# Per-step preparation of the Mamba operands, and the start-up order of the first batch

A Trainium2 kernel in Tile, reviewed for correctness before it was run.

## The reference

~~~python
import numpy as np
import jax
import jax.numpy as jnp
def _softmax(x, axis=-1):
    return jax.nn.softmax(x, axis=axis)
def _gelu(x):
    return jax.nn.gelu(x, approximate=True)
def _silu(x):
    return jax.nn.silu(x)
def _sigmoid(x):
    return jax.nn.sigmoid(x)
def _layernorm(x, axis=-1, eps=1e-5):
    m = jnp.mean(x, axis=axis, keepdims=True)
    v = jnp.var(x, axis=axis, keepdims=True)
    return (x - m) / jnp.sqrt(v + eps)
def _scatter_add(tgt, idx, src, axis=0):
    return tgt.at[idx].add(src)
def _segment_sum(src, seg, n):
    return jax.ops.segment_sum(src, seg, n)
kernel_name = 'mk_conv_attn_hybrid_d2_conv_nchw384_cb52df'
def setup_inputs(seed: int = 0):
    np.random.seed(seed)
    _w = jnp.asarray
    def _rec_inputs():
        import jax
        import jax.numpy as jnp
        _gk = jax.random.key(seed)
        x = -0.0005963 + 1.001 * jax.random.normal(jax.random.fold_in(_gk, 1), (8, 384, 32, 32), jnp.float32)
        return x
    x = _rec_inputs()
    def _L0_conv_setup():
        import jax, jax.numpy as jnp
        import numpy as np
        D_STATE = 16
        D_CONV = 4
        def rmsnorm(x, w, eps=1e-06):
            return x * jax.lax.rsqrt(jnp.mean(x * x, axis=-1, keepdims=True) + eps) * w
        def silu(x):
            return x * jax.nn.sigmoid(x)
        def mamba(x, in_proj_w, conv1d_w, conv1d_b, x_proj_w, dt_proj_w, dt_proj_b, A_log, D_param, out_proj_w):
            B, L, C = x.shape
            dt_rank = dt_proj_w.shape[1]
            xz = jnp.einsum('blc,ec->ble', x, in_proj_w)
            u, z = jnp.split(xz, 2, axis=-1)
            uc = jax.lax.conv_general_dilated(u.transpose(0, 2, 1), conv1d_w[:, None, :], (1,), [(D_CONV - 1, 0)], dimension_numbers=('NCH', 'OIH', 'NCH'), feature_group_count=C)
            u = silu((uc + conv1d_b[None, :, None]).transpose(0, 2, 1))
            x_dbl = jnp.einsum('blc,ec->ble', u, x_proj_w)
            dt, Bm, Cm = jnp.split(x_dbl, [dt_rank, dt_rank + D_STATE], axis=-1)
            delta = jax.nn.softplus(jnp.einsum('blr,dr->bld', dt, dt_proj_w) + dt_proj_b)
            A = -jnp.exp(A_log)
            deltaA = jnp.exp(delta[..., None] * A)
            deltaBu = (delta * u)[..., None] * Bm[:, :, None, :]
            def step(h, inp):
                dA, dBu, c = inp
                h = dA * h + dBu
                return (h, jnp.einsum('bdn,bn->bd', h, c))
            h0 = jnp.zeros((B, C, D_STATE), x.dtype)
            _, ys = jax.lax.scan(step, h0, (deltaA.transpose(1, 0, 2, 3), deltaBu.transpose(1, 0, 2, 3), Cm.transpose(1, 0, 2)))
            y = ys.transpose(1, 0, 2) + u * D_param
            y = y * silu(z)
            return jnp.einsum('bld,od->blo', y, out_proj_w)
        key = jax.random.key(seed)
        ks = jax.random.split(key, 10)
        B, C, H, W = (8, 384, 32, 32)
        dt_rank = 24
        s = 0.02
        f32 = jnp.float32
        return {'x': jax.random.normal(ks[0], (B, C, H, W), f32), 'norm_w': jnp.ones((C,), f32), 'in_proj_w': jax.random.normal(ks[1], (2 * C, C), f32) * s, 'conv1d_w': jax.random.normal(ks[2], (C, D_CONV), f32) * 0.2, 'conv1d_b': jnp.zeros((C,), f32), 'x_proj_w': jax.random.normal(ks[3], (dt_rank + 2 * D_STATE, C), f32) * s, 'dt_proj_w': jax.random.normal(ks[4], (C, dt_rank), f32) * 0.1, 'dt_proj_b': jax.random.uniform(ks[5], (C,), f32, -4.0, -2.0), 'A_log': jnp.log(jnp.tile(jnp.arange(1, D_STATE + 1, dtype=f32), (C, 1))), 'D_param': jnp.ones((C,), f32), 'out_proj_w': jax.random.normal(ks[6], (C, C), f32) * s, 'scale_mod': jnp.full((1,), 0.25, f32), 'dw_w': jax.random.normal(ks[7], (C, 3, 3), f32) * 0.1, 'dw_b': jnp.zeros((C,), f32), 'res_scale': jnp.full((1,), 0.5, f32)}
    _L0_conv_all = _L0_conv_setup()
    _L0_conv_in = {k: v for k, v in _L0_conv_all.items() if k in ('norm_w', 'in_proj_w', 'conv1d_w', 'conv1d_b', 'x_proj_w', 'dt_proj_w', 'dt_proj_b', 'A_log', 'D_param', 'out_proj_w', 'scale_mod', 'dw_w', 'dw_b', 'res_scale', )}
    del _L0_conv_all
    def _L1_attn_setup():
        import jax, jax.numpy as jnp
        import numpy as np
        B, T, D, K = (8, 2048, 384, 64)
        def _rope(x):
            k = x.shape[-1]
            t = x.shape[-2]
            inv_freq = 1.0 / 10000.0 ** (jnp.arange(0, k, 2, dtype=jnp.float32) / k)
            ang = jnp.arange(t, dtype=jnp.float32)[:, None] * inv_freq
            cos = jnp.repeat(jnp.cos(ang), 2, axis=-1)
            sin = jnp.repeat(jnp.sin(ang), 2, axis=-1)
            x1 = x[..., ::2]
            x2 = x[..., 1::2]
            x_rot = jnp.stack([-x2, x1], axis=-1).reshape(x.shape)
            return x * cos + x_rot * sin
        key = jax.random.key(seed)
        k1, k2, k3, k4 = jax.random.split(key, 4)
        return {'x': jax.random.normal(k1, (B, T, D), dtype=jnp.float32), 'Wq': jax.random.normal(k2, (D, K), dtype=jnp.float32) * 0.02, 'Wk': jax.random.normal(k3, (D, K), dtype=jnp.float32) * 0.02, 'Wv': jax.random.normal(k4, (D, D), dtype=jnp.float32) * 0.02}
    _L1_attn_all = _L1_attn_setup()
    _L1_attn_in = {k: v for k, v in _L1_attn_all.items() if k in ('Wq', 'Wk', 'Wv', )}
    del _L1_attn_all
    def _L1_ffn_setup():
        import jax, jax.numpy as jnp
        import numpy as np
        D_MODEL = 384
        D_FF = 1536
        key = jax.random.key(seed)
        k_x, k1, k2, k3, k4 = jax.random.split(key, 5)
        std = 0.02
        return {'x': jax.random.normal(k_x, (16, 2048, D_MODEL), dtype=jnp.float32), 'c_fc_1': std * jax.random.normal(k1, (1536, 32), dtype=jnp.float32), 'c_fc_2': std * jax.random.normal(k2, (1, 12), dtype=jnp.float32), 'c_proj_1': std * jax.random.normal(k3, (32, 1536), dtype=jnp.float32), 'c_proj_2': std * jax.random.normal(k4, (12, 1), dtype=jnp.float32)}
    _L1_ffn_all = _L1_ffn_setup()
    _L1_ffn_in = {k: v for k, v in _L1_ffn_all.items() if k in ('c_fc_1', 'c_fc_2', 'c_proj_1', 'c_proj_2', )}
    del _L1_ffn_all
    return {
        "x": x,
        "L0_conv_norm_w": _L0_conv_in["norm_w"],
        "L0_conv_in_proj_w": _L0_conv_in["in_proj_w"],
        "L0_conv_conv1d_w": _L0_conv_in["conv1d_w"],
        "L0_conv_conv1d_b": _L0_conv_in["conv1d_b"],
        "L0_conv_x_proj_w": _L0_conv_in["x_proj_w"],
        "L0_conv_dt_proj_w": _L0_conv_in["dt_proj_w"],
        "L0_conv_dt_proj_b": _L0_conv_in["dt_proj_b"],
        "L0_conv_A_log": _L0_conv_in["A_log"],
        "L0_conv_D_param": _L0_conv_in["D_param"],
        "L0_conv_out_proj_w": _L0_conv_in["out_proj_w"],
        "L0_conv_scale_mod": _L0_conv_in["scale_mod"],
        "L0_conv_dw_w": _L0_conv_in["dw_w"],
        "L0_conv_dw_b": _L0_conv_in["dw_b"],
        "L0_conv_res_scale": _L0_conv_in["res_scale"],
        "L1_attn_Wq": _L1_attn_in["Wq"],
        "L1_attn_Wk": _L1_attn_in["Wk"],
        "L1_attn_Wv": _L1_attn_in["Wv"],
        "L1_ffn_c_fc_1": _L1_ffn_in["c_fc_1"],
        "L1_ffn_c_fc_2": _L1_ffn_in["c_fc_2"],
        "L1_ffn_c_proj_1": _L1_ffn_in["c_proj_1"],
        "L1_ffn_c_proj_2": _L1_ffn_in["c_proj_2"],
    }
def reference(x, L0_conv_norm_w, L0_conv_in_proj_w, L0_conv_conv1d_w, L0_conv_conv1d_b, L0_conv_x_proj_w, L0_conv_dt_proj_w, L0_conv_dt_proj_b, L0_conv_A_log, L0_conv_D_param, L0_conv_out_proj_w, L0_conv_scale_mod, L0_conv_dw_w, L0_conv_dw_b, L0_conv_res_scale, L1_attn_Wq, L1_attn_Wk, L1_attn_Wv, L1_ffn_c_fc_1, L1_ffn_c_fc_2, L1_ffn_c_proj_1, L1_ffn_c_proj_2):
    import jax
    import jax.numpy as jnp
    def _L0_conv_ref(x, norm_w, in_proj_w, conv1d_w, conv1d_b, x_proj_w, dt_proj_w, dt_proj_b, A_log, D_param, out_proj_w, scale_mod, dw_w, dw_b, res_scale):
        import jax, jax.numpy as jnp
        import numpy as np
        D_STATE = 16
        D_CONV = 4
        def rmsnorm(x, w, eps=1e-06):
            return x * jax.lax.rsqrt(jnp.mean(x * x, axis=-1, keepdims=True) + eps) * w
        def silu(x):
            return x * jax.nn.sigmoid(x)
        def mamba(x, in_proj_w, conv1d_w, conv1d_b, x_proj_w, dt_proj_w, dt_proj_b, A_log, D_param, out_proj_w):
            B, L, C = x.shape
            dt_rank = dt_proj_w.shape[1]
            xz = jnp.einsum('blc,ec->ble', x, in_proj_w)
            u, z = jnp.split(xz, 2, axis=-1)
            uc = jax.lax.conv_general_dilated(u.transpose(0, 2, 1), conv1d_w[:, None, :], (1,), [(D_CONV - 1, 0)], dimension_numbers=('NCH', 'OIH', 'NCH'), feature_group_count=C)
            u = silu((uc + conv1d_b[None, :, None]).transpose(0, 2, 1))
            x_dbl = jnp.einsum('blc,ec->ble', u, x_proj_w)
            dt, Bm, Cm = jnp.split(x_dbl, [dt_rank, dt_rank + D_STATE], axis=-1)
            delta = jax.nn.softplus(jnp.einsum('blr,dr->bld', dt, dt_proj_w) + dt_proj_b)
            A = -jnp.exp(A_log)
            deltaA = jnp.exp(delta[..., None] * A)
            deltaBu = (delta * u)[..., None] * Bm[:, :, None, :]
            def step(h, inp):
                dA, dBu, c = inp
                h = dA * h + dBu
                return (h, jnp.einsum('bdn,bn->bd', h, c))
            h0 = jnp.zeros((B, C, D_STATE), x.dtype)
            _, ys = jax.lax.scan(step, h0, (deltaA.transpose(1, 0, 2, 3), deltaBu.transpose(1, 0, 2, 3), Cm.transpose(1, 0, 2)))
            y = ys.transpose(1, 0, 2) + u * D_param
            y = y * silu(z)
            return jnp.einsum('bld,od->blo', y, out_proj_w)
        B, C, H, W = x.shape
        x_cl = x.transpose(0, 2, 3, 1)
        xn_cl = rmsnorm(x_cl, norm_w)
        x_norm = xn_cl.transpose(0, 3, 1, 2)
        x_flat = xn_cl.reshape(B, H * W, C)
        mparams = (in_proj_w, conv1d_w, conv1d_b, x_proj_w, dt_proj_w, dt_proj_b, A_log, D_param, out_proj_w)
        fwd = mamba(x_flat, *mparams)
        bwd = jnp.flip(mamba(jnp.flip(x_flat, axis=1), *mparams), axis=1)
        g = (fwd + bwd) * scale_mod
        global_feat = g.reshape(B, H, W, C).transpose(0, 3, 1, 2)
        conv = jax.lax.conv_general_dilated(x_norm, dw_w[:, None, :, :], (1, 1), [(1, 1), (1, 1)], dimension_numbers=('NCHW', 'OIHW', 'NCHW'), feature_group_count=C)
        local_feat = jax.nn.sigmoid(conv + dw_b[None, :, None, None]) * x_norm
        return x + res_scale * (global_feat + local_feat)
    def _L1_attn_ref(x, Wq, Wk, Wv):
        import jax, jax.numpy as jnp
        import numpy as np
        B, T, D, K = (8, 2048, 384, 64)
        def _rope(x):
            k = x.shape[-1]
            t = x.shape[-2]
            inv_freq = 1.0 / 10000.0 ** (jnp.arange(0, k, 2, dtype=jnp.float32) / k)
            ang = jnp.arange(t, dtype=jnp.float32)[:, None] * inv_freq
            cos = jnp.repeat(jnp.cos(ang), 2, axis=-1)
            sin = jnp.repeat(jnp.sin(ang), 2, axis=-1)
            x1 = x[..., ::2]
            x2 = x[..., 1::2]
            x_rot = jnp.stack([-x2, x1], axis=-1).reshape(x.shape)
            return x * cos + x_rot * sin
        q = _rope(x @ Wq)
        k = _rope(x @ Wk)
        v = x @ Wv
        scores = jnp.einsum('btk,bsk->bts', q, k) / K ** 0.5
        t = x.shape[1]
        causal = jnp.tril(jnp.ones((t, t), dtype=bool))
        scores = jnp.where(causal, scores, -jnp.inf)
        w = jax.nn.softmax(scores, axis=-1)
        return jnp.einsum('bts,bsd->btd', w, v)
    def _L1_ffn_ref(x, c_fc_1, c_fc_2, c_proj_1, c_proj_2):
        import jax, jax.numpy as jnp
        import numpy as np
        D_MODEL = 384
        D_FF = 1536
        w_fc = jnp.kron(c_fc_1, c_fc_2)
        w_proj = jnp.kron(c_proj_1, c_proj_2)
        h = x @ w_fc.T
        h = jax.nn.gelu(h, approximate=False)
        out = h @ w_proj.T
        return out
    def _gn(v, G=32, eps=1e-5):
        B_, C_, H_, W_ = v.shape
        g = v.reshape(B_, G, C_ // G, H_, W_)
        m = jnp.mean(g, axis=(2, 3, 4), keepdims=True)
        s = jnp.var(g, axis=(2, 3, 4), keepdims=True)
        return ((g - m) / jnp.sqrt(s + eps)).reshape(v.shape)
    def _ln_c(v, eps=1e-6):
        m = jnp.mean(v, axis=1, keepdims=True)
        s = jnp.var(v, axis=1, keepdims=True)
        return (v - m) / jnp.sqrt(s + eps)
    def _ln_t(v, eps=1e-5):
        m = jnp.mean(v, axis=-1, keepdims=True)
        s = jnp.var(v, axis=-1, keepdims=True)
        return (v - m) / jnp.sqrt(s + eps)
    def _to_tokens(v):
        B_, C_, H_, W_ = v.shape
        return v.reshape(B_, C_, H_ * W_).transpose(0, 2, 1)
    def _from_tokens(t, like):
        B_, C_, H_, W_ = like.shape
        return t.transpose(0, 2, 1).reshape(B_, C_, H_, W_)
    x = _L0_conv_ref(x, L0_conv_norm_w, L0_conv_in_proj_w, L0_conv_conv1d_w, L0_conv_conv1d_b, L0_conv_x_proj_w, L0_conv_dt_proj_w, L0_conv_dt_proj_b, L0_conv_A_log, L0_conv_D_param, L0_conv_out_proj_w, L0_conv_scale_mod, L0_conv_dw_w, L0_conv_dw_b, L0_conv_res_scale)
    t = _to_tokens(x)
    t = t + _L1_attn_ref(_ln_t(t), L1_attn_Wq, L1_attn_Wk, L1_attn_Wv)
    t = t + _L1_ffn_ref(_ln_t(t), L1_ffn_c_fc_1, L1_ffn_c_fc_2, L1_ffn_c_proj_1, L1_ffn_c_proj_2)
    x = _from_tokens(t, x)
    return x
~~~

## The kernel before

This version produced NaN or inf:

~~~text
NonfiniteError: up_0_102 has 192 nan elements, 0.2912621359223301%
~~~

Parts that the change does not touch are left out, as marked.

~~~python
import math
from contextlib import ExitStack
import concourse.bass as bass
import concourse.tile as tile
from concourse import mybir
from concourse._compat import with_exitstack
from concourse.masks import make_causal_mask, make_identity
F32 = mybir.dt.float32
AF = mybir.ActivationFunctionType
ALU = mybir.AluOpType
AX = mybir.AxisListType
P = 128
HB = 512
STEPS = [(1, 1), (1, 0), (0, 0), (0, 1)]
POOL_C = (1, 4, 7)
TMP, SIDE = 5, 4
REPS = 4
RUSH = 3.0
START, LATER = -40.0, -8.0
class _Op:
    __slots__ = (
        "eng", "call", "args", "kw", "due", "rush", "seq", "cost", "tail", "bytes", "table", "batch", "tiles", "rank",
# ... lines 23 to 31 left out
class Plan:
    SETS = {
# ... lines 34 to 36 left out
    SWITCH = 1.3
    LOOSE = ("w", "tmp", "side")
    HURRY = 16.0
    PATIENCE = 3.0
    HOP = 0.15
    RATE = 260e3
    LAND = 2.2
    AHEAD = 9.0
    FAR = 1 << 24
# ... lines 46 to 58 left out
    def tile(self, pool, shape, tag, bufs=1):
        if tag not in self.slots:
            self.slots[tag] = [
                pool.tile(shape, F32, tag=f"{tag}{i}", name=f"{tag}_{i}") for i in range(bufs)
# ... lines 63 to 76 left out
    def add(self, eng, call, method, args, kw):
# ... lines 78 to 111 left out
        self.ops.append(op)
    def spread(self, gen, a, e):
        marks = [len(self.ops)]
        for _ in gen:
# ... lines 116 to 171 left out
    def order(self):
# ... lines 173 to 195 left out
        def closed(name):
# ... lines 197 to 204 left out
            return True
        def at(op):
            t = op.ready
            for name in op.tiles:
# ... lines 209 to 219 left out
        while len(started) < total:
# ... lines 221 to 256 left out
            for name in op.tiles:
                users[name] -= 1
                last[name] = max(last.get(name, 0.0), done)
                if not users[name]:
                    free[tag_of[name]].append((last[name], self.slot[name]))
            for o in op.succ:
                o.left -= 1
                o.ready = max(o.ready, end if o.eng == e and not op.bytes else done)
                if not o.left:
                    cand[o.eng].append(o)
        self.started = started
        return [op for _, op in started]
    def issue(self):
        table = None
        with self.tc.manual_schedule():
            for op in self.order():
                if op.table is not None and op.table != table:
                    table = op.table
                    self.nc.scalar.preload_act_table_set(table)
# ... lines 276 to 298 left out
):
    nc = tc.nc
    NB, C, H, W = x.shape
    L = H * W
    NC = C // P
    NS = a_log.shape[1]
    R = dt_wT.shape[0]
    NX = xp_wT.shape[1]
    NJ = cp1T.shape[1]
    NI = C // NJ
    NF = cp1T.shape[0] // P
    NG = P // NJ
    CG = 16
    NE = P // CG
    SG = NS // NE
    NQ = 4
    NU = C // (NQ * CG)
    NT = HB // P
    HR = HB // W
    const = ctx.enter_context(tc.tile_pool(name="const", bufs=1))
    l0 = ctx.enter_context(tc.tile_pool(name="l0", bufs=1))
    l1 = ctx.enter_context(tc.tile_pool(name="l1", bufs=1))
    dram = ctx.enter_context(tc.tile_pool(name="dram", bufs=1, space=bass.MemoryType.DRAM))
    ps_y = ctx.enter_context(tc.tile_pool(name="ps_y", bufs=1, space=bass.MemoryType.PSUM))
    ps_b = ctx.enter_context(tc.tile_pool(name="ps_b", bufs=1, space=bass.MemoryType.PSUM))
    ps_w = ctx.enter_context(tc.tile_pool(name="ps_w", bufs=1, space=bass.MemoryType.PSUM))
    rota = ["w"]
    def bank():
        rota.append(rota.pop(0))
        if rota[-1] == "w":
            return plan.tile(ps_w, [P, HB], "w", 2)
        return plan.tile(ps_b, [P, HB], rota[-1])
# ... lines 331 to 333 left out
    ident = const.tile([P, P], F32, name="ident")
    make_identity(nc, ident)
    ones = const.tile([P, P], F32, name="ones")
    nc.vector.memset(ones, 1.0)
    eps = const.tile([P, 2], F32, name="eps")
    nc.vector.memset(eps[:, 0:1], 1e-6)
    nc.vector.memset(eps[:, 1:2], 1e-5)
    cmask = const.tile([P, P], F32, name="cmask")
    make_causal_mask(nc, cmask, -1e30)
    def weight(shape, nm):
        return plan.tile(const, shape, nm)
    def load(src, shape, nm, eng=plan.sync):
        t = weight(shape, nm)
        eng.dma_start(t, src)
        return t
    plan.due = START
    vec = load(vecs, [P, 5, NC], "vec")
    v_norm, v_cb, v_dtb, v_d, v_dwb = (vec[:, i] for i in range(5))
    plan.due = START + 0.2
    win = load(in_wT[:, :C].rearrange("(cc p) e -> p cc e", p=P), [P, NC, C], "win")
    xp = plan.tile(l0, [P, HB], "tmp", TMP)[:, : NC * NX].rearrange("p (cc e) -> p cc e", cc=NC)
    plan.sync.dma_start(xp, xp_wT.rearrange("(cc p) e -> p cc e", p=P))
    HP = P // 2
    dtw = weight([HP + R, C], "dtw")
    for d in range(2):
        plan.sync.dma_start(dtw[d * HP : d * HP + R], dt_wT)
    xps = weight([P, NC, HP], "xps")
    plan.vector.memset(xps, 0.0)
    plan.vector.tensor_copy(xps[:, :, :R], xp[:, :, :R])
# ... lines 363 to 369 left out
    KT = conv1d_w.shape[1]
    BC = P // KT
    cw = weight([P, 2, C // BC], "cw")
    taps = conv1d_w.rearrange("(i c) k -> c k i", c=BC)
    for k in range(KT):
        plan.gpsimd.dma_start(cw[k::KT, 0], taps[:, k])
        plan.gpsimd.dma_start(cw[k::KT, 1], taps[:, KT - 1 - k])
    same = weight([P, BC], "same")
    plan.vector.reduce_sum(same, ident.rearrange("p (c k) -> p c k", k=KT), axis=AX.X)
    cwt = weight([P, 2, C // BC, BC], "cwt")
    for d in (1, 0):
        for i in range(C // BC):
            plan.vector.tensor_scalar_mul(cwt[:, d, i], same, cw[:, d, i : i + 1])
    UP = KT - 1
    up = plan.tile(dram, [C, L + 2 * UP], "up")
    WP = W + 1
    XP = 1 + (H + 2) * WP
    xq = plan.tile(dram, [C, XP], "xq")
    none = weight([P, NC, WP + 1], "none")
    plan.vector.memset(none, 0.0)
    for to, at, n in ((up, 0, UP), (up, L + UP, UP), (xq, 0, WP + 1), (xq, XP - WP, WP)):
        plan.gpsimd.dma_start(
            to[:, at : at + n].rearrange("(cc p) t -> p cc t", p=P), none[:, :, :n]
        )
    nega = weight([P, C // CG, SG], "nega")
    logs = a_log.rearrange("(j c q) n -> j q c n", c=CG, q=NQ)
    for j in range(C // CG // NQ):
        for q in range(NQ):
            for g in range(SG):
                plan.gpsimd.dma_start(
                    nega[:, j * NQ + q, g : g + 1], logs[j, q, :, g * NE : (g + 1) * NE]
                )
    negf = nega.rearrange("p j g -> p (j g)")
    plan.scalar.activation(negf, negf, AF.Exp)
    plan.vector.tensor_scalar_mul(negf, negf, -1.0)
    ddiag = weight([P, NC, P], "ddiag")
    turn = "p (r q) -> p q r"
    for cc in range(NC):
        plan.gpsimd.tensor_scalar(
            ddiag[:, cc].rearrange("p (q r) -> p q r", q=NQ), ident.rearrange(turn, q=NQ),
            v_d[:, cc : cc + 1], None, ALU.mult,
        )
    held = weight([P, CG], "held")
    plan.vector.reduce_sum(held, ident.rearrange("p (c n) -> p c n", n=NE), axis=AX.X)
    sel = weight([P, 2, 2 * CG], "sel")
    plan.vector.memset(sel, 0.0)
# ... lines 416 to 426 left out
    KW = dw_w.shape[2]
# ... lines 428 to 432 left out
    plan.vector.reduce_sum(
        alike, ident[: KW * BC, : KW * BC].rearrange("p (c k) -> p c k", k=KW), axis=AX.X
    )
    cit = weight([KW * BC, KW, C // BC, BC], "cit")
# ... lines 437 to 439 left out
    raw = plan.tile(l0, [P, NQ, HB], "hs", 5).rearrange("p q t -> p (q t)")[:, : NC * C]
# ... lines 441 to 443 left out
    for cc in range(NC):
        for m in range(NC):
            cols = slice(m * P, (m + 1) * P)
            plan.gpsimd.tensor_copy(
                wz[:, cc, cols].rearrange("p (q r) -> p q r", q=NQ),
                raw[:, cc, cols].rearrange(turn, q=NQ),
# ... lines 450 to 464 left out
    K = wq.shape[1]
    for nm, w in (("wqs", wq), ("wks", wk)):
# ... lines 467 to 469 left out
        for cc in range(NC):
            plan.vector.tensor_scalar_mul(pairs[:, cc, 1, :, 0], pairs[:, cc, 0, :, 1], -1.0)
            plan.vector.tensor_copy(pairs[:, cc, 1, :, 1], pairs[:, cc, 0, :, 0])
        qk.append(t)
    wqs, wks = qk
    sscale = 1.0 / K**0.5
    fold = weight([P, P], "fold")
    for i in range(2):
        plan.vector.tensor_add(fold[:, i * K : (i + 1) * K], ident[:, :K], ident[:, K:])
    every = weight([P, NJ], "every")
    plan.vector.tensor_add(every, ident[:, :NJ], ident[:, NJ : 2 * NJ])
    for g in range(2, NG):
        plan.vector.tensor_add(every, every, ident[:, g * NJ : (g + 1) * NJ])
    emat = weight([P, NJ, NI], "emat")
    plan.vector.tensor_mul(
# ... lines 485 to 491 left out
    def tmp():
        return plan.tile(l0, [P, HB], "tmp", TMP)
# ... lines 494 to 500 left out
    def norm_in(b, h):
        xt = load_x(b, h)
        yield
        if b not in xn_t:
            xn_t[b] = plan.tile(l0, [P, NC, H, WP], "xn")
# ... lines 506 to 519 left out
        plan.vector.memset(padded[:, :, :, W:], 0.0)
        at = 1 + (h * HR + 1) * WP
        for cc in range(NC):
            plan.sync.dma_start(
                xq[cc * P : (cc + 1) * P, at : at + HR * WP],
                padded[:, cc].rearrange("p r w -> p (r w)"),
            )
        yield
        for m in range(NC):
            pu = bank()
# ... lines 530 to 535 left out
            u = tmp()
            plan.scalar.copy(u, pu)
            plan.sync.dma_start(up[m * P : (m + 1) * P, UP + h * HB : UP + (h + 1) * HB], u)
            yield
    sg_t = {}
    def conv(b, h):
        for cc in range(NC):
            rep = []
            for i in range(P // BC):
                rep.append(reps()[: KW * BC, : (HR + KW - 1) * WP])
                row = xq[cc * P + i * BC : cc * P + (i + 1) * BC]
                src = bass.AP(
                    row.tensor, row.offset + h * HR * WP,
                    [row.ap[0], (1, KW), (1, (HR + KW - 1) * WP - 1)],
                )
                plan.sync.dma_start(rep[-1][:, : (HR + KW - 1) * WP - 1], src)
            yield
            pc = bank()
            for r in range(KW):
                for i in range(P // BC):
                    img = rep[i].rearrange("p (r w) -> p r w", w=WP)
                    plan.tensor.matmul(
                        pc[i * BC : (i + 1) * BC].rearrange("p (r w) -> p r w", w=W),
                        cit[:, r, cc * (P // BC) + i], img[:, r : r + HR, :W],
                        start=r == 0, stop=r == KW - 1, skip_group_check=True,
                    )
            sg = sg_t[b, h, cc] = tmp()
            plan.scalar.activation(sg, pc, AF.Identity, bias=v_dwb[:, cc : cc + 1])
            yield
    lx_t, zs_t = {}, {}
    def local(b, h):
        cols = slice(h * HB, (h + 1) * HB)
        lx = lx_t[b, h] = plan.tile(dram, [C, HB], "lx", 4)
        for cc in range(NC):
# ... lines 570 to 573 left out
            sgi = sg.rearrange("p (r w) -> p r w", w=W)
            plan.gpsimd.tensor_mul(sgi, sgi, xn_of(b, h)[:, cc])
            plan.gpsimd.tensor_add(xt, xt, sg)
            plan.sync.dma_start(lx[cc * P : (cc + 1) * P], xt)
            yield
    def gate(b, h):
        z = z_t[b, h] = plan.tile(l0, [P, NC, HB], "uc", 2)
        for m in range(NC):
            pz = bank()
            for cc in range(NC):
# ... lines 584 to 587 left out
                )
            plan.scalar.copy(z[:, m], pz)
            yield
    def keep_gate(b, h):
        zs = zs_t[b, h] = plan.tile(dram, [P, NC, HB], "zs", 4)
        plan.sync.dma_start(zs, z_t[b, h])
    uc_t, prep_t = {}, {}
    def reps():
        return plan.tile(l0, [P, (HR + KW - 1) * WP], "rep", REPS)
    def conv_tokens(b, h, dirs):
        a, e = (0 if 0 in dirs else UP), HB + (UP if 1 in dirs else 0)
        for d in dirs:
            uc_t[b, STEPS.index((d, h))] = plan.tile(l0, [P, NC, HB], "uc", 2)
        for cc in range(NC):
            rep = []
            for i in range(P // BC):
                rep.append(reps())
                row = up[cc * P + i * BC : cc * P + (i + 1) * BC]
                src = bass.AP(
                    row.tensor, row.offset + h * HB + a, [row.ap[0], (1, KT), (1, e - a)]
                )
                plan.sync.dma_start(rep[i][:, a:e], src)
            yield
            for d in dirs:
                pc = bank()
                for i in range(P // BC):
                    plan.tensor.matmul(
                        pc[i * BC : (i + 1) * BC], cwt[:, d, cc * (P // BC) + i],
                        rep[i][:, d * UP : d * UP + HB],
                        start=True, stop=True, skip_group_check=True,
                    )
                plan.scalar.activation(
                    uc_t[b, STEPS.index((d, h))][:, cc], pc, AF.Identity,
                    bias=v_cb[:, cc : cc + 1],
                )
            yield
    ud_t = {}
    def prepare(b, h, together=True):
        steps = [STEPS.index((d, h)) for d in (1, 0)]
        px = bank()
        for cc in range(NC):
            for i, si in enumerate(steps):
                plan.tensor.matmul(
                    px[i * HP : (i + 1) * HP], xps[:, cc], uc_t[b, si][:, cc],
                    start=cc == 0, stop=cc == NC - 1, skip_group_check=True,
                )
        xd = plan.tile(l0, [P, HB], "xd")
        plan.scalar.copy(xd, px)
        kept = []
        for i, si in enumerate(steps):
            bd = plan.tile(dram, [2 * NS, HB], "bd", 8)
            plan.sync.dma_start(bd, xd[i * HP + R : i * HP + NX])
            kept.append(
                [plan.tile(dram, [NC * 2 * CG, NQ * HB], nm, 8) for nm in ("dd", "db")]
            )
            prep_t[b, si] = (bd, *kept[i])
        yield
        def rates(i, cc):
            pd = bank()
            plan.tensor.matmul(
                pd, dtw[i * HP : i * HP + R, cc * P : (cc + 1) * P], xd[i * HP : i * HP + R],
                start=True, stop=True,
            )
            return pd
        def store(i, cc, pd):
            sp, dl = tmp(), tmp()
            bias = v_dtb[:, cc : cc + 1]
            plan.scalar.activation(sp, pd, AF.Abs, bias=bias)
            plan.scalar.activation(dl, pd, AF.Relu, bias=bias)
            plan.scalar.activation(sp, sp, AF.Exp, scale=-1.0)
            plan.scalar.activation(sp, sp, AF.Ln, bias=ones[:, 0:1])
            plan.gpsimd.tensor_add(dl, dl, sp)
            plan.gpsimd.tensor_mul(sp, uc_t[b, steps[i]][:, cc], dl)
            for kd, t in zip(kept[i], (dl, sp)):
                rows = kd[cc * 2 * CG : (cc + 1) * 2 * CG]
                plan.sync.dma_start(rows.rearrange("r (q t) -> (r q) t", q=NQ), t)
        if together:
            for cc in range(NC):
                pds = [rates(i, cc) for i in range(2)]
                for i in range(2):
                    store(i, cc, pds[i])
                yield
        else:
            for i in range(2):
                for cc in range(NC):
                    store(i, cc, rates(i, cc))
                yield
        ud = ud_t[b, h] = plan.tile(dram, [C, HB], "ud", 4)
        u2 = uc_t[b, steps[0]]
        for cc in range(NC):
            plan.gpsimd.tensor_add(u2[:, cc], u2[:, cc], uc_t[b, steps[1]][:, cc])
            plan.sync.dma_start(ud[cc * P : (cc + 1) * P], u2[:, cc])
        yield
    y_t = {}
    def side():
        return plan.tile(l0, [P, HB], "side", SIDE)
    def scan(b, si):
        d, h = STEPS[si]
        bd, dd, db = prep_t[b, si]
        ud = ud_t[b, h]
        save, restore = si in (0, 2), si in (1, 3)
        n_u = NU * SG
        t0 = (4 * b + si) * n_u
        br = []
        for g in range(SG):
            plan.due = t0 + g - 4.0
            br.append(plan.tile(l0, [P, HB], "br", 3))
            plan.sync.dma_start(
                br[g], bd[g:NS:SG].unsqueeze(0).to_broadcast([CG, NE, HB])
            )
        plan.due = t0 - 1.5
        cr = plan.tile(l0, [P, SG, HB], "cr")
        rows = bd[NS:].rearrange("(n g) t -> n (g t)", g=SG)
        plan.sync.dma_start(
            cr.rearrange("p g t -> p (g t)"),
            rows.unsqueeze(0).to_broadcast([CG, NE, SG * HB]),
        )
        cb = []
        for g in range(SG):
            plan.due = t0 + g - 0.3
            cb.append(plan.tile(ps_b, [P, HB], "cb", SG))
            plan.scalar.copy(cb[g], cr[:, g])
        for k in range(n_u):
            q, g = divmod(k, SG)
            cc, part = divmod(q, 2)
            t = t0 + k
            if g == 0:
                rows = slice(q * CG, (q + 1) * CG)
                wide = [CG, NE, NQ * HB]
                plan.due = t - 3.6
                du = plan.tile(l0, [P, NQ, HB], "hs", 5)
                plan.sync.dma_start(
                    du.rearrange("p q t -> p (q t)"), db[rows].unsqueeze(1).to_broadcast(wide)
                )
                plan.due = t - 3.4
                dl = []
                for i in range(NQ):
                    dl.append(plan.tile(l0, [P, HB], "dl", 5))
                    plan.sync.dma_start(
                        dl[-1],
                        dd[rows, i * HB : (i + 1) * HB].unsqueeze(1).to_broadcast([CG, NE, HB]),
                    )
                if part == 0:
                    plan.due = t - 2.0
                    ut = side()
                    plan.sync.dma_start(
                        ut, y_t[b, h, cc] if si >= 2 else ud[cc * P : (cc + 1) * P]
                    )
                    plan.due, plan.rush = t + 0.5, RUSH
                    y = plan.tile(ps_y, [P, HB], "y")
                    plan.tensor.matmul(y, ident if si >= 2 else ddiag[:, cc], ut, start=True,
                                       stop=False, skip_group_check=True)
                    plan.rush = 0.0
            plan.due = t - 1.5
            hs = du if g == SG - 1 else plan.tile(l0, [P, NQ, HB], "hs", 5)
            plan.gpsimd.tensor_mul(hs, du, br[g].unsqueeze(1).to_broadcast([P, NQ, HB]))
            for i in range(NQ):
                j = (2 * cc + part) * NQ + i
                plan.due = t + (-0.8, -0.6, -0.4, 0.01)[i]
                da = plan.tile(ps_b, [P, HB], "da", 3)
                plan.scalar.activation(da, dl[i], AF.Exp, scale=nega[:, j, g : g + 1])
                plan.due = t + 0.18 * i
                o, a = hs[:, i], da
                if d:
                    o, a = o[:, ::-1], a[:, ::-1]
                init = carry[:, k, i : i + 1] if restore else 0.0
                plan.vector.tensor_tensor_scan(o, a, o, init, ALU.mult, ALU.add)
            if save:
                plan.due, plan.rush = t + 0.6, RUSH
                plan.scalar.copy(carry[:, k], hs[:, :, 0 if d else HB - 1])
                plan.rush = 0.0
            plan.due = t + 0.7
            if k in POOL_C:
                plan.gpsimd.tensor_mul(hs, hs, cr[:, g].unsqueeze(1).to_broadcast([P, NQ, HB]))
            else:
                plan.vector.tensor_mul(hs, hs, cb[g].unsqueeze(1).to_broadcast([P, NQ, HB]))
            plan.due, plan.rush = t + 1.2, RUSH
            done = part == 1 and g == SG - 1
            for i in range(NQ):
                plan.tensor.matmul(
                    y[i * 2 * CG : (i + 1) * 2 * CG], sel[:, part], hs[:, i],
                    start=False, stop=done, skip_group_check=True,
                )
            plan.rush = 0.0
            if done:
                if si < 2:
                    plan.due, plan.rush = t + 1.25, RUSH
                    ys = side()
                    plan.scalar.copy(ys, y)
                    plan.rush = 0.0
                    y_t[b, h, cc] = plan.tile(dram, [P, HB], "yd", 8)
                    plan.sync.dma_start(y_t[b, h, cc], ys)
                else:
                    plan.due = t - 1.0
                    if cc == 0:
                        yz_t[b, h] = []
                    yz = side()
                    yz_t[b, h].append(yz)
                    plan.sync.dma_start(yz, zs_t[b, h][:, cc])
                    plan.due, plan.rush = t + 1.25, RUSH
# ... lines 788 to 790 left out
    def project(b, h, t1):
        yz = yz_t[b, h]
        lx = []
        for cc in range(NC):
            lx.append(tmp())
            plan.sync.dma_start(lx[cc], lx_t[b, h][cc * P : (cc + 1) * P])
        yield
        for i in range(NT):
            cols = slice(i * P, (i + 1) * P)
            po = bank()
            for cc in range(NC):
                plan.tensor.matmul(
                    po[:, :C], yz[cc][:, cols], wout[:, cc], start=cc == 0, stop=False,
                    skip_group_check=True,
                )
            for cc in range(NC):
                plan.tensor.matmul(
                    po[:, cc * P : (cc + 1) * P], lx[cc][:, cols], ident,
                    start=False, stop=cc == NC - 1, is_transpose=True, skip_group_check=True,
                )
            plan.scalar.copy(t1[:, h * NT + i], po[:, :C])
            yield
    def token_norm(t1, ti0):
        mv = plan.tile(l1, [P, NT, 2], "mv")
        for i in range(NT):
            st = plan.tile(l1, [P, nc.vector.BN_STATS_DIM], "st", 2)
            plan.vector.bn_stats(st, t1[:, ti0 + i])
            plan.vector.bn_aggr(mv[:, i], st)
        nrm = plan.tile(l1, [P, 2, NT], "nrm", 2)
        plan.scalar.activation(nrm[:, 0], mv[:, :, 1], AF.Ln, bias=eps[:, 1:2])
        plan.scalar.activation(nrm[:, 0], nrm[:, 0], AF.Exp, scale=-0.5)
        plan.gpsimd.tensor_scalar_mul(nrm[:, 1], mv[:, :, 0], -1.0)
        plan.gpsimd.tensor_mul(nrm[:, 1], nrm[:, 1], nrm[:, 0])
        return nrm
    def normed(t1, ti0, nrm, i):
        xt = plan.tile(l1, [P, C], "xt", 2)
# ... lines 827 to 832 left out
    def attention(b, hh, t1):
        if b not in kv_t:
            kv_t[b] = (
                plan.tile(l1, [P, L], "k"),
                plan.tile(l1, [P, L // P, C], "v"),
# ... lines 838 to 840 left out
        nrm = token_norm(t1, hh * NT)
        yield
        xT = plan.tile(l1, [P, NF, HB // 2], "gl").rearrange("p f t -> p (f t)")
        xT = xT[:, : NC * HB].rearrange("p (cc t) -> p cc t", cc=NC)
        for i in range(NT):
            xt = normed(t1, hh * NT, nrm, i)
            pt = bank()
            for cc in range(NC):
                plan.tensor.transpose(
                    pt[:, cc * P : (cc + 1) * P], xt[:, cc * P : (cc + 1) * P], ident
                )
            plan.scalar.copy(
                xT[:, :, i * P : (i + 1) * P],
                pt[:, :C].rearrange("p (cc t) -> p cc t", cc=NC),
            )
            yield
        cs = tmp()
        plan.sync.dma_start(cs, rope[:, half])
        def turned(w, nm):
            dst = plan.tile(l1, [P, HB], "q")
# ... lines 861 to 865 left out
        kp = turned(wks, "kp")
        yield
        pk = bank()
        plan.tensor.matmul(pk, fold, kp, start=True, stop=True)
        plan.scalar.copy(k_all[:, half], pk)
        yield
        q = turned(wqs, "q")
        yield
        for i in range(NT):
            pv = bank()
            for cc in range(NC):
# ... lines 877 to 879 left out
                )
            plan.scalar.copy(v_all[:, hh * NT + i], pv[:, :C])
            yield
        for i in range(NT):
            ti = hh * NT + i
            spans = [(s, min(s + HB, (ti + 1) * P)) for s in range(0, (ti + 1) * P, HB)]
            ng = len(spans)
            sm = plan.tile(l1, [P, 8], "sm", 2)
            scores = []
            for g, (s0, s1) in enumerate(spans):
                pg = bank()
                diag = g == ng - 1
                plan.tensor.matmul(
                    pg[:, : s1 - s0], q[:, i * P : (i + 1) * P], k_all[:, s0:s1],
                    start=True, stop=not diag,
                )
                if diag:
                    plan.tensor.matmul(
                        pg[:, s1 - s0 - P : s1 - s0], ident, cmask, start=False, stop=True
                    )
                plan.vector.reduce_max(sm[:, g : g + 1], pg[:, : s1 - s0], axis=AX.X)
                scores.append(pg)
            if ng == 2:
                plan.vector.reduce_max(sm[:, 3:4], sm[:, 0:2], axis=AX.X)
            top = sm[:, 3:4] if ng == 2 else sm[:, 0:1]
            plan.vector.tensor_scalar_mul(sm[:, 2:3], top, -sscale)
            pr = []
            for g, (s0, s1) in enumerate(spans):
                pr.append(plan.tile(l1, [P, HB], "p", 3))
# ... lines 909 to 911 left out
                )
            yield
            total = sm[:, 4:5]
            if ng == 2:
# ... lines 916 to 919 left out
            for g, (s0, s1) in enumerate(spans):
                pg = bank()
                for s in range(s0, s1, P):
                    plan.tensor.transpose(
                        pg[:, s - s0 : s - s0 + P], pr[g][:, s - s0 : s - s0 + P], ident
                    )
                pT.append(plan.tile(l1, [P, HB], "p", 3))
                plan.scalar.copy(pT[g][:, : s1 - s0], pg[:, : s1 - s0])
            yield
            pa = bank()
            for j in range(ti + 1):
# ... lines 931 to 936 left out
            )
            yield
    def feed_forward(b, hh, t1, direct=False):
        nrm = token_norm(t1, hh * NT)
        yield
        xr = plan.tile(l1, [P, NT, NJ], "xr")
        for i in range(NT):
            xt = normed(t1, hh * NT, nrm, i).rearrange("p (j i) -> p j i", i=NI)
            plan.gpsimd.tensor_mul(xt, xt, c2.unsqueeze(1).to_broadcast([P, NJ, NI]))
            plan.vector.reduce_sum(xr[:, i], xt, axis=AX.X)
            yield
        px = bank()
        for i in range(NT):
            for g in range(2):
                plan.tensor.matmul(
                    px[g * NJ : (g + 1) * NJ, i * P : (i + 1) * P], xr[:, i], ident,
                    start=True, stop=True, skip_group_check=True,
                )
        xrT = plan.tile(l1, [P, HB], "q")[: 2 * NJ]
        plan.scalar.copy(xrT, px[: 2 * NJ])
        yield
        ob = plan.tile(l1, [P, HB], "p", 3)
        FT = HB // 2
        for t0 in range(0, HB, FT):
            gl = plan.tile(l1, [P, NF, FT], "gl")
            for f0 in range(0, NF // 2, 2):
                ph = [bank(), bank()]
                for i in range(2):
                    for g in range(2):
                        rows = slice(g * NJ, (g + 1) * NJ)
                        plan.tensor.matmul(
                            ph[g][:, i * FT : (i + 1) * FT], fc1s[rows, f0 + i],
                            xrT[rows, t0 : t0 + FT], start=True, stop=True,
                            skip_group_check=True,
                        )
                for i in range(2):
                    o = gl[:, 2 * f0 + i : 2 * f0 + 4 : 2]
                    v = ph[i].rearrange("p (f t) -> p f t", f=2)
                    if direct:
                        plan.batch = ("gelu", b, hh)
                        plan.scalar.activation(o, v, AF.Gelu)
                        plan.batch = None
                    else:
                        plan.scalar.copy(o, v)
                yield
            if not direct:
                glf = gl.rearrange("p f t -> p (f t)")
                plan.scalar.activation(glf, glf, AF.Gelu)
            po = bank()
            for f in range(NF):
                g = f % NG
                plan.tensor.matmul(
                    po[g * NJ : (g + 1) * NJ, :FT], cp1s[:, factor[f // 2][f % 2]], gl[:, f],
                    start=f < NG, stop=f >= NF - NG, skip_group_check=True,
                )
            plan.scalar.copy(ob[:, t0 : t0 + FT], po[:, :FT])
            yield
        for cc in range(NC):
            pf = bank()
            plan.tensor.matmul(
                pf, emat[:, cc * P : (cc + 1) * P], ob, start=True, stop=False,
                skip_group_check=True,
            )
            for i in range(NT):
                plan.tensor.matmul(
                    pf[:, i * P : (i + 1) * P],
                    t1[:, hh * NT + i, cc * P : (cc + 1) * P], ident,
                    start=False, stop=i == NT - 1, is_transpose=True, skip_group_check=True,
                )
            os = tmp()
            plan.scalar.copy(os, pf)
            plan.sync.dma_start(ov[b, cc, :, hh * HB : (hh + 1) * HB], os)
            yield
    def activated(at, silus, tanhs=()):
        plan.due, plan.batch = at, ("silu", at)
        for t in silus:
            f = t.rearrange("p a b -> p (a b)")
            plan.scalar.activation(f, f, AF.Silu)
        for sg in tanhs:
            plan.scalar.activation(sg, sg, AF.Tanh, scale=0.5)
        plan.batch = None
    def local_branch(b, h, a, e):
        plan.spread(gate(b, h), a, a + 0.4 * (e - a))
        plan.spread(conv(b, h), a + 0.15 * (e - a), a + 0.85 * (e - a))
        m = a + 0.86 * (e - a)
        activated(m, [z_t[b, h]], [sg_t[b, h, cc] for cc in range(NC)])
        plan.due = m + 0.01
        keep_gate(b, h)
        plan.spread(local(b, h), m + 0.02, e)
    LAST = 12.0
    PER = 4 * NU * SG
    for b in range(NB):
        B = b * PER
        if b == 0:
            plan.spread(norm_in(b, 1), START + 0.1, START + 2)
            plan.spread(conv_tokens(b, 1, (1, 0)), START + 2.1, START + 4)
            activated(START + 4, [uc_t[b, 0], uc_t[b, 3]])
            plan.spread(prepare(b, 1, False), START + 4.1, START + 6)
            plan.spread(norm_in(b, 0), START + 6.1, START + 8)
            plan.spread(conv_tokens(b, 0, (1, 0)), START + 8.1, START + 10)
            activated(START + 10, [uc_t[b, 1], uc_t[b, 2]])
            plan.spread(prepare(b, 0), 1, 7)
            local_branch(b, 0, 12, 18)
            local_branch(b, 1, 18, 23)
        else:
            first, rate = (23.0, 0.5) if b == 1 else (B - PER, 1.0)
            def at(v):
                return first + rate * v
            plan.spread(norm_in(b, 1), at(2), at(7))
            plan.spread(norm_in(b, 0), at(7), at(12))
            plan.spread(conv_tokens(b, 1, (1, 0)), at(12), at(16))
            activated(at(16), [uc_t[b, 0], uc_t[b, 3]])
            plan.spread(prepare(b, 1), at(16.1), at(22))
            plan.spread(conv_tokens(b, 0, (1, 0)), at(22), at(26))
            activated(at(26), [uc_t[b, 1], uc_t[b, 2]])
            plan.spread(prepare(b, 0), at(26.1), at(32))
            local_branch(b, 0, at(33), at(40))
            local_branch(b, 1, at(40), at(47))
        last = b == NB - 1
        t1 = plan.tile(l1, [P, L // P, C], "t1")
        for si, (d, h) in enumerate(STEPS):
            e = B + (si + 1) * NU * SG
            scan(b, si)
            if si >= 2:
                if last and si == 3:
                    rota[:] = ["w", "da", "cb", "w", "da", "cb", "da"]
                plan.rush = LAST if last else 0.0
                plan.spread(project(b, h, t1), e + 0.45, e + 2.4)
                plan.rush = 0.0
        if last:
            rota[:] = ["w"]
            plan.rush = LAST
            plan.spread(attention(b, 0, t1), B + 38.5, B + 40.5)
            plan.spread(feed_forward(b, 0, t1), B + 40.5, B + 43)
            plan.rush = 0.0
            rota[:] = ["w", "da", "cb", "w", "da", "cb", "da"]
            plan.spread(attention(b, 1, t1), B + 62, B + 74)
            plan.spread(feed_forward(b, 1, t1, True), B + 74, B + 83)
        else:
            late = (39, 54, 62, 74, 83) if b < NB - 2 else (39, 50, 56, 66, 72)
            plan.spread(attention(b, 0, t1), B + late[0], B + late[1])
            plan.spread(feed_forward(b, 0, t1), B + late[1], B + late[2])
            plan.spread(attention(b, 1, t1), B + late[2], B + late[3])
            plan.spread(feed_forward(b, 1, t1), B + late[3], B + late[4])
    plan.issue()
def _arrays(i):
    import numpy as np
    a = {k: np.asarray(v) for k, v in i.items()}
    C = a["x"].shape[1]
    L = a["x"].shape[2] * a["x"].shape[3]
    K = a["L1_attn_Wq"].shape[1]
    NJ = a["L1_ffn_c_fc_1"].shape[1]
# ... lines 1089 to 1091 left out
    inv = f32(1.0) / f32(10000.0) ** (np.arange(0, K, 2, dtype=f32) / f32(K))
    ang = (np.arange(L, dtype=f32)[:, None] * inv).astype(f32)
    ang = np.repeat(ang, 2, axis=-1).T
    vecs = [channels(n) for n in (
# ... lines 1096 to 1101 left out
    return {
# ... lines 1103 to 1110 left out
        "vecs": np.stack(vecs, axis=1),
        "row": np.concatenate(rows)[None, :],
        "wq": a["L1_attn_Wq"],
        "wk": a["L1_attn_Wk"],
# ... lines 1115 to 1119 left out
def kernel(**inputs):
# ... lines 1121 to 1124 left out
    from concourse.bass_utils import run_bass_kernel_spmd as _run
    nc = _bacc.Bacc("TRN2", target_bir_lowering=False, num_devices=1)
    arrays, args = {}, []
    for name, a in _arrays(inputs).items():
        a = _np.ascontiguousarray(a)
        arrays[f"in_{name}_dram"] = a
        args.append(
            nc.dram_tensor(
# ... lines 1133 to 1135 left out
    args.append(
        nc.dram_tensor(
# ... lines 1138 to 1145 left out
~~~

## The change

The first backward scan needs only the second half of the tokens, so batch 0 should prepare step 0 alone, as early as possible. It should prepare the forward step of that half only after the first half has been normalised and projected. `prepare` now takes a list of steps, stores one `u` sum under the first step of the list, and `scan` adds whatever sum is stored for its own step. In batch 0, step 3 therefore starts its `y` accumulator from both the D term and the saved backward result.

~~~diff
--- before.py
+++ after.py
@@ -621,19 +621,18 @@
                     bias=v_cb[:, cc : cc + 1],
                 )
             yield
     ud_t = {}
-    def prepare(b, h, together=True):
-        steps = [STEPS.index((d, h)) for d in (1, 0)]
+    def prepare(b, steps):
         px = bank()
         for cc in range(NC):
             for i, si in enumerate(steps):
                 plan.tensor.matmul(
                     px[i * HP : (i + 1) * HP], xps[:, cc], uc_t[b, si][:, cc],
                     start=cc == 0, stop=cc == NC - 1, skip_group_check=True,
                 )
         xd = plan.tile(l0, [P, HB], "xd")
-        plan.scalar.copy(xd, px)
+        plan.scalar.copy(xd[: len(steps) * HP], px[: len(steps) * HP])
         kept = []
         for i, si in enumerate(steps):
             bd = plan.tile(dram, [2 * NS, HB], "bd", 8)
             plan.sync.dma_start(bd, xd[i * HP + R : i * HP + NX])
@@ -660,32 +659,27 @@
             plan.gpsimd.tensor_mul(sp, uc_t[b, steps[i]][:, cc], dl)
             for kd, t in zip(kept[i], (dl, sp)):
                 rows = kd[cc * 2 * CG : (cc + 1) * 2 * CG]
                 plan.sync.dma_start(rows.rearrange("r (q t) -> (r q) t", q=NQ), t)
-        if together:
-            for cc in range(NC):
-                pds = [rates(i, cc) for i in range(2)]
-                for i in range(2):
-                    store(i, cc, pds[i])
-                yield
-        else:
-            for i in range(2):
-                for cc in range(NC):
-                    store(i, cc, rates(i, cc))
-                yield
-        ud = ud_t[b, h] = plan.tile(dram, [C, HB], "ud", 4)
-        u2 = uc_t[b, steps[0]]
-        for cc in range(NC):
-            plan.gpsimd.tensor_add(u2[:, cc], u2[:, cc], uc_t[b, steps[1]][:, cc])
-            plan.sync.dma_start(ud[cc * P : (cc + 1) * P], u2[:, cc])
+        for cc in range(NC):
+            pds = [rates(i, cc) for i in range(len(steps))]
+            for i, pd in enumerate(pds):
+                store(i, cc, pd)
+            yield
+        ud = ud_t[b, steps[0]] = plan.tile(dram, [C, HB], "ud", 4)
+        u = uc_t[b, steps[0]]
+        for cc in range(NC):
+            for si in steps[1:]:
+                plan.gpsimd.tensor_add(u[:, cc], u[:, cc], uc_t[b, si][:, cc])
+            plan.sync.dma_start(ud[cc * P : (cc + 1) * P], u[:, cc])
         yield
     y_t = {}
     def side():
         return plan.tile(l0, [P, HB], "side", SIDE)
     def scan(b, si):
         d, h = STEPS[si]
         bd, dd, db = prep_t[b, si]
-        ud = ud_t[b, h]
+        ud = ud_t.get((b, si))
         save, restore = si in (0, 2), si in (1, 3)
         n_u = NU * SG
         t0 = (4 * b + si) * n_u
         br = []
@@ -728,16 +722,21 @@
                         dd[rows, i * HB : (i + 1) * HB].unsqueeze(1).to_broadcast([CG, NE, HB]),
                     )
                 if part == 0:
                     plan.due = t - 2.0
-                    ut = side()
-                    plan.sync.dma_start(
-                        ut, y_t[b, h, cc] if si >= 2 else ud[cc * P : (cc + 1) * P]
-                    )
+                    parts = []
+                    if ud is not None:
+                        parts.append((ddiag[:, cc], ud[cc * P : (cc + 1) * P]))
+                    if si >= 2:
+                        parts.append((ident, y_t[b, h, cc]))
+                    held_in = [side() for _ in parts]
+                    for sb, (_, src) in zip(held_in, parts):
+                        plan.sync.dma_start(sb, src)
                     plan.due, plan.rush = t + 0.5, RUSH
                     y = plan.tile(ps_y, [P, HB], "y")
-                    plan.tensor.matmul(y, ident if si >= 2 else ddiag[:, cc], ut, start=True,
-                                       stop=False, skip_group_check=True)
+                    for i, (w, _) in enumerate(parts):
+                        plan.tensor.matmul(y, w, held_in[i], start=i == 0, stop=False,
+                                           skip_group_check=True)
                     plan.rush = 0.0
             plan.due = t - 1.5
             hs = du if g == SG - 1 else plan.tile(l0, [P, NQ, HB], "hs", 5)
             plan.gpsimd.tensor_mul(hs, du, br[g].unsqueeze(1).to_broadcast([P, NQ, HB]))
@@ -1028,15 +1027,18 @@
     for b in range(NB):
         B = b * PER
         if b == 0:
             plan.spread(norm_in(b, 1), START + 0.1, START + 2)
-            plan.spread(conv_tokens(b, 1, (1, 0)), START + 2.1, START + 4)
-            activated(START + 4, [uc_t[b, 0], uc_t[b, 3]])
-            plan.spread(prepare(b, 1, False), START + 4.1, START + 6)
+            plan.spread(conv_tokens(b, 1, (1,)), START + 2.1, START + 4)
+            activated(START + 4, [uc_t[b, 0]])
+            plan.spread(prepare(b, [0]), START + 4.1, START + 6)
             plan.spread(norm_in(b, 0), START + 6.1, START + 8)
             plan.spread(conv_tokens(b, 0, (1, 0)), START + 8.1, START + 10)
             activated(START + 10, [uc_t[b, 1], uc_t[b, 2]])
-            plan.spread(prepare(b, 0), 1, 7)
+            plan.spread(prepare(b, [1, 2]), 1, 7)
+            plan.spread(conv_tokens(b, 1, (0,)), 7, 9)
+            activated(9, [uc_t[b, 3]])
+            plan.spread(prepare(b, [3]), 9.1, 12)
             local_branch(b, 0, 12, 18)
             local_branch(b, 1, 18, 23)
         else:
             first, rate = (23.0, 0.5) if b == 1 else (B - PER, 1.0)
@@ -1045,12 +1047,12 @@
             plan.spread(norm_in(b, 1), at(2), at(7))
             plan.spread(norm_in(b, 0), at(7), at(12))
             plan.spread(conv_tokens(b, 1, (1, 0)), at(12), at(16))
             activated(at(16), [uc_t[b, 0], uc_t[b, 3]])
-            plan.spread(prepare(b, 1), at(16.1), at(22))
+            plan.spread(prepare(b, [0, 3]), at(16.1), at(22))
             plan.spread(conv_tokens(b, 0, (1, 0)), at(22), at(26))
             activated(at(26), [uc_t[b, 1], uc_t[b, 2]])
-            plan.spread(prepare(b, 0), at(26.1), at(32))
+            plan.spread(prepare(b, [1, 2]), at(26.1), at(32))
             local_branch(b, 0, at(33), at(40))
             local_branch(b, 1, at(40), at(47))
         last = b == NB - 1
         t1 = plan.tile(l1, [P, L // P, C], "t1")
~~~

## The check

The check is the build for the chip, then a run in the instruction-level simulator with its race detector on. The run must end, and the outputs must be finite and agree with the reference within bounds. The ways it can end:

A. it passes
B. a data race: two accesses to the same memory (SBUF, PSUM or DRAM) that nothing orders, a PSUM bank conflict among them
C. a semaphore race: a wait that different increments can meet, or an increment or clear that is not ordered with a wait and can change what the wait sees
D. deadlock or hang: instructions wait on each other for ever, whether the build finds the cycle, the simulator stops, or the run times out
E. NaN or inf turns up in an output or on the way
F. wrong values: finite, but they differ from the reference by more than the check allows
G. a read of memory that was never written or still holds another tile's data, or an access out of bounds
H. the build refuses the kernel: no space, an operand or instruction that the hardware rules do not allow, or a check of the builder such as low-precision accumulation
I. the chip stops the program with an error

## The review, before the run

**The earlier NaN.** 192 of 65920 elements is 32 rows × 6 out of 32·4·515, which is one `rep` load of `conv_tokens(b, 1, (1, 0))`. With `a = 0` and `h = 1` the four windows start at columns 512 to 515. Columns 512..514 belong to token half 0, which `norm_in(b, 0)` wrote only later. The windows meet them 3+2+1+0 = 6 times per row, which matches exactly.

With `dirs=(1,)`, `a` is `UP` = 3, so the load covers 515..1029. That is half 1 plus the zeroed right pad. `conv_tokens(b, 0, (1, 0))` covers 0..517: left pad, half 0 and three columns of half 1, all written by earlier code. The late `(0,)` load covers 512..1026, after both `norm_in` calls. Later batches run both halves first. The cause is removed.

**`rep` columns.** `(1,)` fills 3:515 and the matmul reads `d * UP : d * UP + HB` = 3:515. `(0,)` fills and reads 0:512. Safe.

**Partial `px`/`xd`.** One step writes PSUM rows 0:64. The copy is cut to `len(steps) * HP` rows, and later reads stay in rows 0:56. No unwritten PSUM is read.

**D term.**
- Batch 0 keeps `ud` under 0 (u of step 0), 1 (u1+u2) and 3 (u3).
- Scans 0, 1 and 3 add these through `ddiag`. Scan 2 finds none and starts from `ident` alone.
- Later batches use `[0, 3]` and `[1, 2]`, so every u is added once.
- Both seeds land in the same permuted row order, because `y_t` is a copy of `y`. `start=i == 0` clears once and the second matmul accumulates, as the Trainium skill's "PSUM — Partial Sum Buffer" page describes.

**`uc`, two slots.** The order is uc0, uc1, uc2, uc3, z, z. uc0 dies with `prepare(b, [0])`, the pair with `[1, 2]`, and uc3 with `[3]`, before `gate`. At most two are live in program order.

**DRAM slots.** `ud` has 4 slots. Batch 0 takes three, batch 1 takes the fourth and then the one scan 0 has left. `bd`, `dd` and `db` still use four per batch out of eight. `yd` holds six of eight.

**Deadlines.** A scan has 12 units. Step 1 is prepared by 7 and first fetched near 8. Step 3 is prepared by 12 and fetched from 32.

**`side`, four slots, the least trusted place.** In batch 0, scan 3 takes two `side` tiles per `cc` where one was taken before. Near 34 the first two `yz` tiles of scan 2 are held until `project`. Then three loads want slots: the last `yz` (35 − 1.0 = 34.0) and the two seeds (36 − 2.0 = 34.0).

If both seeds opened first, all four slots would be full. The seeds would wait for the single `y` bank, `y` would wait for the last `yz`, and `project` would also wait for it. That is a cycle. `"side"` is in `LOOSE`, and the body of `closed` is not shown.

The last `yz` is created earlier and is consumed earlier (36.25 against 36.5). A tie broken by `seq`, or by the consumer's time, opens it first. One seed then takes the fourth slot and the other waits for a slot: the first seed's matmul or `project` frees one, and neither depends on the second seed. That costs time only.

The peak at `cc = 2` of scan 3 is yz0, yz1 and two seeds, which is exactly four. The matmul frees the seeds before the third `yz` must open. Program order is feasible with four slots.

**Ordering.** Semaphores come from Tile over physical tiles. The change adds no hand-made wait and no new kind of access, only more matmuls and DMAs of existing forms. Each store to `ud` follows the add through `u[:, cc]`.

**Numerics.** The sums are regrouped in fp32 only. The softplus and silu forms are unchanged.

Chances: A 69, B 5, C 1, D 10, E 4, F 5, G 2, H 3, I 1.
Forecast: A.

## The result

The version passed the check.

## Why

**Loads from `up`: the earlier run decides.** Token `t` sits in column `UP + t` of `up`, with `UP` = 3. The earlier version called `conv_tokens(b, 1, (1, 0))` before `norm_in(b, 0)`.

`a, e = (0 if 0 in dirs else UP), HB + (UP if 1 in dirs else 0)` then gave 0 and 515. The windows started at columns 512 to 515 and took in columns 512..514, which belong to half 0. They meet those columns 3+2+1+0 = 6 times per row. Over `BC` = 32 rows that is 192, the count in `up_0_102 has 192 nan elements`, and 192 / (32·4·515) is the printed percentage.

The new code asks for three ranges in batch 0:
- `(1,)` on half 1 reads 515..1029: half 1 and the zeroed right pad.
- `(1, 0)` on half 0 reads 0..517: left pad, half 0 and three columns of half 1.
- `(0,)` on half 1 reads 512..1026, after both `norm_in` calls.

Each column has a writer earlier in code order. The tile's read-after-write dependency then orders the DMAs. Keeping `(1, 0)` in the first call would have read the same unwritten columns again.

**Half-filled `px`.** With one step, the matmuls write rows 0:64 only. `plan.scalar.copy(xd[: len(steps) * HP], px[: len(steps) * HP])` stays inside them, and the later reads end at row 56. The old whole-tile copy would have read rows that this list of steps had not written (not run).

**The D term.** Batch 0 stores `ud` under steps 0, 1 and 3, holding u0, u1+u2 and u3. `ud_t.get((b, si))` finds nothing for scan 2. So half 1 gets u0 in scan 0 and u3 in scan 3, and half 0 gets its sum in scan 1. In scan 3, `start=i == 0` makes the second seed matmul add to the first. With `start=True` on both, the second would have overwritten the D term of u3, giving finite wrong values (not run).

**Two `uc` slots.** In code order uc0 ends with `prepare(b, [0])`, before uc1 and uc2 open. Those two end with `prepare(b, [1, 2])`, and uc3 ends with `prepare(b, [3])`, before `gate` asks for a slot. The in-place add into `u` follows every `store` that reads it.

**Four `side` slots.** Near unit 34 of batch 0, scan 2 holds two `yz` tiles for `project` and wants a third. Scan 3 wants two seeds, so five requests meet four slots. The third `yz` comes first in code and needs the first seeds' room only if they open before it. In that bad order the seeds would wait for the single `y` bank. That bank would wait for the third `yz`, and the `yz` for a slot.

The pass shows that the generated order avoids this cycle. At `cc` = 2 of scan 3, once `project` has released scan 2's three tiles, the demand is yz0, yz1 and two seeds, exactly four.

**Not settled.** The runs do not show which rule keeps both seeds from opening before the third `yz`: `closed` is largely left out. Nor do they show how far the due times could move before the order changed. The earlier run stopped at its first NaN, so it does not show how the rest of that version would have run.

## On a chip

The pass does not show that the softplus and silu values keep within the bounds on silicon: the Trainium skill's "ScalarE: Activation LUTs" page reports `exp` off by up to 165 ULP there, and nothing shown says whether the simulator evaluates the same tables. Whether the earlier first scan saves time on a chip is likewise not shown.

## The review in hindsight

The forecast was right. The deciding step was turning the earlier message into an address range: 192 elements as 32 rows × 6, then columns 512..514, then the three new ranges checked against their writers. That tied the old failure to one call and showed that the changed calls no longer reach unwritten columns. The check of the D term step by step, and of `start=i == 0`, closed the main route to wrong values.

The least supported step is in the `side` paragraph: "A tie broken by `seq`, or by the consumer's time, opens it first." That was inferred from due times while the body of `closed` is left out above. The review said so and kept 10 in 100 for a deadlock, which fits what could be read. The pass confirms that the order is feasible, not that this tie rule is the reason. The "peak" of four named there also counts scan 3's tiles alone: its first `yz` and the two seeds of `cc` = 1 are due at 38.0, while `project`, spread to 38.4, may still hold scan 2's three `yz` tiles.

## What to carry to other kernels

When a change moves a consumer ahead of part of its producer, write out the exact range of each load, overlapping windows and margins included, and name the earlier write of every column. A NaN count in an error can sometimes be factored into rows times overlaps, which helps to identify the load and to check whether a fix removes its cause.

When one accumulator seed becomes two over the same outputs, check that only the first matmul carries the start flag, since the Trainium skill's "PSUM — Partial Sum Buffer" page says a second one clears the bits and overwrites. Also recount the staging slots at the busiest hand-over between loops.
